# A change to a kernel

A Trainium2 kernel in Tile. Each change is traced through the code before it is run; then its result is given, and at the end why.

## The kernel

This version passes the check below. Parts that the changes do not touch are left out, as marked.

~~~python
import math
from contextlib import ExitStack
import concourse.bass as bass
import concourse.tile as tile
from concourse import bass_utils, mybir
from concourse._compat import with_exitstack
from concourse.masks import make_identity
F32 = mybir.dt.float32
F32R = mybir.dt.float32r
BF16 = mybir.dt.bfloat16
I32 = mybir.dt.int32
AF = mybir.ActivationFunctionType
ALU = mybir.AluOpType
AX = mybir.AxisListType
P = 128
T = 512
NT = T // P
DM = 256
NH0, HD0, CH = 16, 16, 64
NE, HF, TOPK = 8, 128, 2
DI, NS = 512, 16
NDI = DI // P
NHL, DH = 8, 64
HID = NHL * DH
# ... lines 25 to 34 stand in the diff
    B = a["x"].shape[0]
    N = B * NT
    MT = -(-(N * TOPK + NE - 1) // MG) * MG
    nc.scalar.preload_act_table_set("natural_log_exp_and_others")
    const = ctx.enter_context(tc.tile_pool(name="const", bufs=1))
    psum = {}
    dram = ctx.enter_context(tc.tile_pool(name="dram", bufs=1, space=bass.MemoryType.DRAM))
    def one(name, pool="one"):
        return psum[pool].tile([P, 512], F32, tag=pool, name=name)
    def two(name):
        return psum["two"].tile([P, 1024], F32, tag="two", name=name)
    def psum_pools(scope, layer, **banks):
        for k, n in banks.items():
            psum[k] = scope.enter_context(
                tc.tile_pool(name=f"ps_{k}{layer}", bufs=n, space=bass.MemoryType.PSUM)
            )
    def per_seq(tag, shape):
# ... lines 52 to 58 stand in the diff
    xr_d = per_seq("xr_d", [P, NT, DM])
# ... lines 60 to 67 stand in the diff
    sc_d = dram.tile([2 * B, T], F32, tag="sc_d", name="sc_d")
    s16 = const.tile([2 * B, T], F32, tag="s16", name="s16")
    cc = const.tile([P, B, NT, 1 + 2 * NS], F32, tag="cc", name="cc")
    cvals = (1e-6, 1e-5, math.log(HD0 ** -0.5), math.log(1.0 / (HD0 * HD0)))
    cst4 = const.tile([P, len(cvals)], F32, tag="cst4", name="cst4")
    for i, v in enumerate(cvals):
        nc.gpsimd.memset(cst4[:, i : i + 1], v)
    eps6, eps5, lnq, lnq2 = (cst4[:, i : i + 1] for i in range(len(cvals)))
    def split(hi, lo, src):
        nc.scalar.copy(hi, src)
        nc.vector.tensor_tensor(lo, src, hi, ALU.subtract)
    def mm3(ps, lhs, rhs, n=2):
        terms = [(h, l, k) for k in range(n) for h, l in ((0, 0), (0, 1), (1, 0))]
        for i, (h, l, k) in enumerate(terms):
            nc.tensor.matmul(ps, lhsT=lhs(h, k), rhs=rhs(l, k), start=(i == 0), stop=(i == len(terms) - 1))
# ... lines 83 to 96 left out
    def norm_stats(pool, src, tag):
# ... lines 98 to 102 left out
        rs = pool.tile([P, NT], F32, tag=f"{tag}_rs", name=f"{tag}_rs")
        nc.scalar.activation(rs, mv[:, :, 1], AF.Ln, bias=eps5)
        nc.scalar.activation(rs, rs, AF.Exp, scale=-0.5)
        return mv, rs
    def sigmoid(dst, src):
        nc.scalar.activation(dst, src, AF.Exp, scale=-1.0)
        nc.vector.tensor_scalar(dst, dst, SAT, None, ALU.min)
        nc.scalar.activation(dst, dst, AF.Ln, bias=1.0)
        nc.scalar.activation(dst, dst, AF.Exp, scale=-1.0)
    def transposed(name, src):
        for k in range(2):
            pt = one(f"{name}_{k}")
            for j in range(NT):
                nc.tensor.transpose(pt[:, j * P : (j + 1) * P], src[:, j, k * P : (k + 1) * P], ident)
            yield k, pt
    def run(streams):
        streams = [[0.0, s] for s in streams]
        while streams:
            s = min(streams, key=lambda s: s[0])
            f = next(s[1], None)
            if f is None:
# ... lines 124 to 129 stand in the diff
        wk = l0.enter_context(tc.tile_pool(name="l0w", bufs=2))
        big = l0.enter_context(tc.tile_pool(name="l0b", bufs=1))
        gates_scope = ExitStack()
        gp = gates_scope.enter_context(tc.tile_pool(name="l0g", bufs=2))
        stage = lambda n, name: gp.tile([P, n], F32, tag="stage", name=name)
        wgate = load_split("wgate", cst, stage)
        wqk = load_split("wqk", cst, stage)
        wvg = load_split("wvg", cst, stage)
        wo = load("wo", cst)
# ... lines 139 to 147 stand in the diff
            out=lblk, in_=lblk, pattern=[[-1, P]], compare_op=ALU.is_gt, fill=0.0, base=0, channel_multiplier=1
        )
        nc.gpsimd.memset(lblk[CH:P, 0:CH], 0.0)
        upper = cst.tile([P, P], F32, tag="upper", name="upper")
        nc.gpsimd.memset(upper, 1.0)
        nc.gpsimd.affine_select(
            out=upper, in_=upper, pattern=[[1, P]], compare_op=ALU.is_ge, fill=0.0, base=0, channel_multiplier=-1
        )
# ... lines 156 to 168 stand in the diff
        nc.vector.memset(onesb, 1.0)
        cones = cst.tile([P, 2], F32, tag="cones", name="cones")
        nc.gpsimd.memset(cones, 0.0)
        nc.gpsimd.memset(cones[0:CH, 0:1], 1.0)
        nc.gpsimd.memset(cones[CH:P, 1:2], 1.0)
        hmask = cst.tile([P, 8], F32, tag="hmask", name="hmask")
        nc.gpsimd.memset(hmask, 1.0)
        nc.gpsimd.affine_select(
            out=hmask, in_=hmask, pattern=[[-HD0, 8]], compare_op=ALU.is_ge, fill=0.0, base=0, channel_multiplier=1
        )
        nc.gpsimd.affine_select(
            out=hmask, in_=hmask, pattern=[[HD0, 8]], compare_op=ALU.is_ge, fill=0.0, base=HD0 - 1,
            channel_multiplier=-1,
        )
# ... lines 183 to 188 stand in the diff
        rows = cst.tile([P, TOPK, N], I32, tag="rows", name="rows")
# ... lines 190 to 207 stand in the diff
            nc.sync.dma_start(out=xnT_d[b], in_=xT.bitcast(F32))
            pg = one(f"pg{b}")
            mm3(pg[0 : NH0 + NE, :], lambda h, k: wgate[:, h, k, :], lambda h, k: xT[:, h, k, :])
            gT = gp.tile([NH0 + NE, T], F32, tag="gT", name=f"gT{b}")
            nc.scalar.copy(gT, pg[0 : NH0 + NE, :])
            pgt = one(f"pgt{b}")
            for j in range(NT):
                nc.tensor.transpose(
                    pgt[:, j * 24 : (j + 1) * 24], gT[:, j * P : (j + 1) * P], ident[0 : NH0 + NE, 0 : NH0 + NE]
# ... lines 217 to 227 left out
        def dispatch():
            with tc.tile_pool(name="disp", bufs=1) as dp:
                def small(shape, name, dt=F32):
                    return dp.tile(shape, dt, tag=name, name=name)
# ... lines 232 to 264 left out
                inc = small([P, NE, N], "inc")
# ... lines 266 to 269 left out
                i128 = small([P, N], "i128")
                nc.gpsimd.iota(i128, [[P, N]], base=0, channel_multiplier=0, allow_small_or_imprecise_dtypes=True)
                cmp = small([P, NE, N], "cmp")
                nc.vector.tensor_tensor(
                    cmp, inc[:, :, N - 1 : N].to_broadcast([P, NE, N]), i128[:, None, :].to_broadcast([P, NE, N]),
                    ALU.is_gt,
                )
                nt = small([P, NE], "nt")
                nc.vector.tensor_reduce(nt, cmp, AX.X, ALU.add)
                ends = small([P, NE], "ends")
                nc.vector.tensor_tensor_scan(ends, cont[:, 0, 1 : 1 + NE], nt, 0.0, ALU.mult, ALU.add)
# ... lines 281 to 291 stand in the diff
                nc.vector.tensor_scalar(sel, sel, -far, far, ALU.mult, ALU.add)
                nc.vector.tensor_tensor(pos, pos, sel, ALU.add)
                nc.vector.tensor_reduce(rowf[:, 0, :], pos, AX.X, ALU.min)
                nc.vector.tensor_copy(rows, rowf)
                for i in range(TOPK):
                    nc.vector.tensor_tensor(
                        ex, pos, rowf[:, i, :, None].to_broadcast([P, N, NE]), ALU.is_equal
                    )
                    nc.vector.tensor_tensor(ex, ex, sp[:, :, 0:NE], ALU.mult)
                    nc.vector.tensor_reduce(gates[:, i, :], ex, AX.X, ALU.add)
                it = small([P, MT], "it")
                nc.gpsimd.iota(it, [[1, MT]], base=0, channel_multiplier=0, allow_small_or_imprecise_dtypes=True)
                big_ = small([P, MT, NE], "big_")
                nc.vector.tensor_tensor(
                    big_, it[:, :, None].to_broadcast([P, MT, NE]), ends[:, None, :].to_broadcast([P, MT, NE]),
                    ALU.is_ge,
# ... lines 308 to 325 stand in the diff
                    )
                    apart(ins, "scatter")
        def apart(ins, key):
            tc.declare_no_dep(ins.ins, group=key, reason="rows of their own")
            tc.add_to_no_dep_group(key, ins.ins)
        def experts(g, mp):
            xs = mp.tile([P, MG, DM], F32, tag="xsr", name=f"xsr{g}")
            r0 = g * MG * P
            nc.sync.dma_start(out=xs, in_=xs_d[r0 : r0 + MG * P, :].rearrange("(q p) d -> p q d", p=P))
            ws = []
            for q in range(MG):
                i = g * MG + q
                w = mp.tile([P, 6 * HF], F32, tag="we", name=f"we{i}", bufs=2 * MG)
                nc.gpsimd.indirect_dma_start(
                    out=w, out_offset=None, in_=a["we"],
                    in_offset=bass.IndirectOffsetOnAxis(ap=wrow[:, i : i + 1], axis=0),
                )
                ws.append(w)
            xT = mp.tile([P, 2, T], F32, tag="xsT", name=f"xsT{g}")
# ... lines 345 to 368 left out
            ins = nc.sync.dma_start(out=ys_d[r0 : r0 + MG * P, :].rearrange("(q p) d -> p q d", p=P), in_=ys)
            apart(ins, "experts")
        def retention(b):
            xT = wk.tile([P, 2, 2, T], F32R, tag="xT", name=f"rxT{b}")
# ... lines 373 to 375 left out
            gtb = gt[:, b * NT : (b + 1) * NT, :]
# ... lines 377 to 381 left out
            nc.tensor.matmul(pd[:, 64:128], lhsT=ublk, rhs=gtf, start=True, stop=True)
            for j in range(NT):
                for hf in range(2):
                    o = 128 + (j * 2 + hf) * 2
                    nc.tensor.matmul(
                        pd[:, o : o + 2],
                        lhsT=gtrep[:, j, hf * 8 : (hf + 1) * 8, :].rearrange("p h d -> p (h d)"),
                        rhs=cones, start=True, stop=True,
                    )
            ed = wk.tile([P, 144], F32, tag="ed", name=f"ed{b}")
# ... lines 392 to 397 stand in the diff
                pp = one(f"pqk{b}_{i}", "proj")
                mm3(pp, lambda h, k: wqk[:, h, k, i * P : (i + 1) * P], lambda h, k: xT[:, h, k, :])
                nc.scalar.copy(dst[:, hf, :], pp)
            yield
            state = None
            for j in range(NT):
                n = f"{b}_{j}"
                j0 = j * P
                pvg, ptk = one(f"pvg{n}", "proj"), one(f"ptk{n}", "proj")
                mm3(pvg, lambda h, k: xT[:, h, k, j0 : j0 + P], lambda h, k: wvg[:, h, k, :])
                for i, src in enumerate((qT, kT)):
                    for hf in range(2):
                        o = (2 * i + hf) * P
                        nc.tensor.transpose(ptk[:, o : o + P], src[:, hf, j0 : j0 + P], ident)
                ssq = wk.tile([P, 3], F32, tag="ssq", name=f"ssq{n}")
                for i, src in enumerate((ptk[:, 0:DM], ptk[:, DM:512], pvg[:, 0:DM])):
# ... lines 414 to 429 stand in the diff
                kd = wk.tile([P, NH0, HD0], F32, tag="kd", name=f"kd{n}")
                nc.vector.tensor_tensor(
                    kd, ptk[:, DM:512].rearrange("p (h d) -> p h d", h=NH0),
# ... lines 433 to 477 stand in the diff
                    first = j == 0 and c == 0
                    if not first:
                        for hf in range(2):
                            nc.tensor.matmul(
                                po[cs, DM + hf * P : DM + (hf + 1) * P],
                                lhsT=qT[:, hf, j0 + c * CH : j0 + (c + 1) * CH],
                                rhs=state[:, hf, :], start=True, stop=True,
                            )
                    if not (j == NT - 1 and c == 1):
# ... lines 487 to 494 stand in the diff
                            new, pkv[:, 0:256].rearrange("p (f e) -> p f e", f=2),
                            bdm[:, None, :].to_broadcast([P, 2, P]), ALU.mult,
                        )
                        if not first:
                            for hf in range(2):
                                e = 128 + (j * 2 + hf) * 2 + c
                                nc.vector.scalar_tensor_tensor(
                                    new[:, hf, :], state[:, hf, :], ed[:, e : e + 1], new[:, hf, :],
                                    ALU.mult, ALU.add,
# ... lines 504 to 534 left out
        def finish(b, fp):
            x1 = fp.tile([P, NT, DM], F32, tag="x1", name=f"x1{b}", bufs=1)
            nc.sync.dma_start(out=x1, in_=xa_d[b])
            for j in range(NT):
                n = b * NT + j
                for i in range(TOPK):
                    ye = fp.tile([P, DM], F32, tag="ye", name=f"ye{n}_{i}", bufs=4)
                    nc.gpsimd.indirect_dma_start(
                        out=ye, out_offset=None, in_=ys_d,
                        in_offset=bass.IndirectOffsetOnAxis(ap=rows[:, i, n : n + 1], axis=0),
# ... lines 545 to 547 left out
            mv, rs = norm_stats(fp, x1, "ln1")
# ... lines 549 to 567 left out
            xT = fp.tile([P, 2, 2, T], F32R, tag="xn1T", name=f"xn1T{b}", bufs=1)
# ... lines 569 to 577 left out
            xd = fp.tile([P, NDI, T], F32, tag="xd", name=f"xd{b}", bufs=1)
# ... lines 579 to 600 left out
            ssm = fp.tile([1 + 2 * NS, T], F32, tag="ssm", name=f"ssm{b}", bufs=1)
            nc.scalar.copy(ssm, pss[0 : 1 + 2 * NS, :])
            nc.sync.dma_start(out=ssm_d[b], in_=ssm)
            dtb = fp.tile([P, T], F32, tag="dtb", name=f"dtb{b}", bufs=1)
            nc.sync.dma_start(out=dtb, in_=ssm_d[b][0:1, :].to_broadcast([P, T]))
            pc = one(f"pc{b}")
            for j in range(NT):
                nc.tensor.transpose(
                    pc[:, j * 33 : (j + 1) * 33], ssm[:, j * P : (j + 1) * P],
                    ident[0 : 1 + 2 * NS, 0 : 1 + 2 * NS],
# ... lines 611 to 633 stand in the diff
                e = fp.tile([P, T], F32, tag="e", name=f"e{b}_{i}")
                dl = fp.tile([P, T], F32, tag="dl", name=f"dl{b}_{i}")
                nc.scalar.activation(e, dtb, AF.Abs, **aff)
                nc.scalar.activation(e, e, AF.Exp, scale=-1.0)
                nc.scalar.activation(e, e, AF.Ln, bias=1.0)
                nc.scalar.activation(dl, dtb, AF.Relu, **aff)
                nc.vector.tensor_tensor(dl, dl, e, ALU.add)
                nc.sync.dma_start(out=delta_d[b][:, i, :], in_=dl)
                nc.vector.tensor_tensor(xd[:, i, :], xd[:, i, :], dl, ALU.mult)
            nc.sync.dma_start(out=u_d[b], in_=xd)
            yield
        lbias = cst.tile([P, 1], F32, tag="lbias", name="lbias")
        nc.vector.memset(lbias, 20.0 * math.log(2.0))
        for b in range(B):
            gate(b)
# ... lines 649 to 654 stand in the diff
              for g in range(MT // MG):
                experts(g, mp)
                yield 0.35 * (g + 1) / (MT // MG)
        def retention_stream():
            for b in range(B):
                for i, _ in enumerate(retention(b)):
                    yield (b + (i + 1) / 9) / B
        def finish_stream():
            yield 0.355
            fp = l0.enter_context(tc.tile_pool(name="l0f", bufs=2))
            for b in range(B):
                at = max(0.36 + 0.64 * b / B, (b + 1) / B + 1e-3)
# ... lines 667 to 670 left out
    R = 2 * B
    psum_pools(ctx, 1, one=2, score=2, flip=2, turn=2)
    cst = ctx.enter_context(tc.tile_pool(name="l1c", bufs=1))
    sp = ctx.enter_context(tc.tile_pool(name="l1s", bufs=1))
    up = ctx.enter_context(tc.tile_pool(name="l1u", bufs=2))
    aneg, wout, gl, gh = (load(k, cst) for k in ("alog", "wout", "gl", "gh"))
    nc.scalar.activation(aneg, aneg, AF.Exp)
    nc.vector.tensor_scalar(aneg, aneg, -1.0, None, ALU.mult)
    before = cst.tile([P, P], F32, tag="before", name="before")
    nc.gpsimd.memset(before, 1.0)
    nc.gpsimd.affine_select(
        out=before, in_=before, pattern=[[-1, P]], compare_op=ALU.is_gt, fill=0.0, base=0, channel_multiplier=1
    )
    das = []
    for i in range(2):
# ... lines 686 to 706 stand in the diff
        nc.gpsimd.affine_select(
            out=logk, in_=logk, pattern=[[0, 1]], compare_op=ALU.is_ge, fill=math.log(KQ), base=-B,
            channel_multiplier=1,
        )
        ca = cst.tile([R, 4], F32, tag="ca", name="ca")
        nsmax, ap, an, nmax = (ca[:, i : i + 1] for i in range(4))
        nc.vector.tensor_reduce(nsmax, s16, AX.X, ALU.max, negate=True)
        nc.vector.tensor_scalar(ap, logk, math.log(T), None, ALU.subtract)
        nc.vector.tensor_scalar(an, ap, -1.0, None, ALU.mult)
        for it in range(ITERS - 1):
            cx = cst.tile([R, T], F32, tag="cx", name=f"cx{it}", bufs=1)
            cs = up.tile([R, 1], F32, tag="cs", name=f"cs{it}")
# ... lines 719 to 722 left out
            nc.vector.tensor_scalar(ap, nmax, cs, logk, ALU.subtract, ALU.add)
            nc.vector.tensor_scalar(an, ap, -1.0, None, ALU.mult)
            yield (it + 1) / ITERS
        nc.vector.tensor_scalar(s16, s16, ap, 0.0, ALU.add, ALU.min)
        nc.scalar.activation(s16, s16, AF.Exp)
        nc.sync.dma_start(out=sc_d, in_=s16)
        psc = one("pscol")
        for j in range(NT):
            nc.tensor.transpose(psc[:, j * R : (j + 1) * R], s16[:, j * P : (j + 1) * P], ident[0:R, 0:R])
        nc.vector.tensor_copy(scol.rearrange("p j r -> p (j r)"), psc[:, 0 : NT * R])
# ... lines 733 to 786 stand in the diff
        nc.sync.dma_start(out=xT.bitcast(F32), in_=xrT_d[b])
        qT = ap.tile([P, NHL // 2, T], F32, tag="qT", name=f"lqT{b}")
        kT = ap.tile([P, NHL // 2, T], F32, tag="kT", name=f"lkT{b}")
        v = ap.tile([P, NT, HID], F32, tag="v", name=f"lv{b}")
        for i in range(NHL // 2):
            for dst, w, sc in ((qT, wql, DH ** -0.5), (kT, wkvl, 1.0)):
                pp = one(f"lpp{b}_{i}")
                mm3(pp, lambda h, k: w[:, h, k, i * P : (i + 1) * P], lambda h, k: xT[:, h, k, :])
                nc.scalar.activation(dst[:, i, :], pp, AF.Copy, scale=sc)
            yield at(0.05 * (i + 1))
        for j in range(NT):
            pv = one(f"lpv{b}_{j}")
# ... lines 799 to 805 stand in the diff
            pSs = [one(f"lps{n}_{r}", "score") for r in range(2)]
            for i in range(NHL // 2):
                for r in range(2):
                    rs = slice(r * DH, (r + 1) * DH)
                    nc.tensor.matmul(
                        pSs[r][:, i * P : (i + 1) * P], lhsT=qT[rs, i, js], rhs=kT[rs, i, js],
# ... lines 812 to 831 left out
            po = one(f"lpav{n}")
            for i in range(NHL // 2):
                for r in range(2):
                    c = (2 * i + r) * DH
                    nc.tensor.matmul(
                        po[r * DH : (r + 1) * DH, i * P : (i + 1) * P], lhsT=v[:, j, c : c + DH],
                        rhs=pnT[:, r, i, :], start=True, stop=True,
                    )
            oT = ap.tile([P, NHL // 2, P], F32, tag="oT", name=f"loT{n}", bufs=2)
            nc.scalar.copy(oT.rearrange("p i t -> p (i t)"), po)
            pl = one(f"lpl{b}_{j}")
            for i in range(NHL // 2):
# ... lines 844 to 852 stand in the diff
        row = ap.tile([P, T], F32, tag="row", name=f"row{b}")
        nc.sync.dma_start(out=row, in_=sc_d[b : b + 1, :].to_broadcast([P, T]))
        xr = ap.tile([P, NT, DM], F32, tag="res", name=f"hxr{b}")
        nc.sync.dma_start(out=xr, in_=xr_d[b])
        xT = ap.tile([P, 2, 2, T], F32R, tag="xrT", name=f"hxT{b}")
        nc.sync.dma_start(out=xT.bitcast(F32), in_=xrT_d[b])
# ... lines 859 to 879 left out
        for j in range(NT):
            ins = nc.gpsimd.indirect_dma_start(
                out=xq_d, out_offset=bass.IndirectOffsetOnAxis(ap=idx[:, j : j + 1], axis=0), in_=xr[:, j, :],
                in_offset=None, bounds_check=NQ - 1, oob_is_err=False,
# ... lines 884 to 895 left out
        qT = ap.tile([P, NHL // 2, T], F32, tag="qT", name=f"hqT{b}")
        kT = ap.tile([P, NHL // 2, T], F32, tag="kT", name=f"hkT{b}")
# ... lines 898 to 912 left out
        for i in range(NHL // 2):
            pTs = []
            for r in range(2):
                n = f"{b}_{i}_{r}"
                rs = slice(r * DH, (r + 1) * DH)
# ... lines 918 to 937 left out
            po = one(f"hpav{b}_{i}")
# ... lines 939 to 947 left out
        for s in range(2):
# ... lines 949 to 954 left out
            nc.scalar.copy(rout[:, s, :], pr[:, 0:DM])
        rout_d = dram.tile([NQ, DM], F32, tag=f"rout{b}", name=f"rout_d{b}")
        nc.sync.dma_start(out=rout_d.rearrange("(s p) d -> p s d", p=P), in_=rout)
        g = ap.tile([P, NT, DM], F32, tag="res", name=f"g{b}")
        nc.gpsimd.memset(g, 0.0)
        for j in range(NT):
            nc.gpsimd.indirect_dma_start(
                out=g[:, j, :], out_offset=None, in_=rout_d,
# ... lines 963 to 975 stand in the diff
            stage = lambda n, name: ap.tile([P, n], F32, tag="pnTh", name=name, bufs=2)
# ... lines 977 to 988 stand in the diff
    run([descent_stream(), ssm_stream(), attention_stream()])
def _layout(i):
    import numpy as np
    def rows(w):
        w = np.asarray(w)
# ... lines 994 to 996 left out
    up = [np.asarray(i[f"L0_ffn_{n}"]).reshape(NE, 2, P, HF).transpose(0, 2, 1, 3).reshape(NE * P, 2 * HF)
# ... lines 998 to 1040 left out
~~~

## The check

Each version is built for the chip and then run in the instruction-level simulator with its race detector on. The run must end, and the outputs must be finite and agree with the reference within bounds. A version can fail by a data race, a semaphore race, a deadlock, NaN or inf, wrong values, a read of memory that it has not written, or a refusal by the build. The simulator fills memory that was never written with NaN and refuses most reads of bytes that still belong to an earlier tile. Tile gives a tile its slot at its first write; tiles of one tag take their slots in the order in which the code first writes them, while other ready work may be reordered; a deadlock over slots is found when the kernel is built. The race detector takes semaphore waits and drains, with what follows from them, as order. Queue order serves between TensorE's matmuls and transposes, except in the row-tile case below; on another engine it does not order a compute instruction's write after an earlier compute instruction's read, whatever the distance. It also counts as data races, when nothing orders them, two engines on one PSUM bank and 32-partition quadrant, reads included; two matmuls from different row tiles of one tiling mode into one bank and quadrant; and two Pool instructions in which different Q7 cores both read or both write the same 16 partitions, the cores being counted from each operand's start partition. A wait on an engine's compute instruction covers its earlier compute instructions. Most reads of SBUF or PSUM bytes last written under another tensor's name are refused, padding included.

## Change 1, to the kernel above

~~~diff
--- before.py
+++ after.py
@@ -25,10 +25,10 @@
 NQ = 256
 KQ, KKV = 288.0, 512.0
 ITERS = 50
-BIG = 30000.0
+BIG = 32768.0
 SAT = 1.0e18
 MG = 4
-HP = 3000
+LEAD = 0.7
 @with_exitstack
 def fused_blocks_kernel(ctx: ExitStack, tc: tile.TileContext, a: dict, out: bass.AP):
     nc = tc.nc
@@ -52,7 +52,7 @@
         return [dram.tile(shape, F32, tag=f"{tag}{b}", name=f"{tag}{b}") for b in range(B)]
     ident = const.tile([P, P], F32, tag="ident", name="ident")
     make_identity(nc, ident)
-    xn_d = per_seq("xn_d", [P, NT, DM])
+    bc_d = per_seq("bc_d", [NT, 2, 2, NH0, CH])
     xnT_d = per_seq("xnT_d", [P, 2, 2, T])
     xa_d = per_seq("xa_d", [P, NT, DM])
     x1_d = per_seq("x1_d", [P, NT, DM])
@@ -60,8 +60,8 @@
     xrT_d = per_seq("xrT_d", [P, 2, 2, T])
     u_d = per_seq("u_d", [P, NDI, T])
     delta_d = per_seq("delta_d", [P, NDI, T])
-    y0_d = per_seq("y0_d", [P, NT, DI])
-    sz_d = per_seq("sz_d", [P, NT, DI])
+    dx_d = per_seq("dx_d", [P, NDI, T])
+    sz_d = per_seq("sz_d", [P, NDI, T])
     ssm_d = per_seq("ssm_d", [1 + 2 * NS, T])
     xs_d = dram.tile([MT * P, DM], F32, tag="xs_d", name="xs_d")
     ys_d = dram.tile([MT * P, DM], F32, tag="ys_d", name="ys_d")
@@ -124,6 +124,7 @@
                 streams.remove(s)
             else:
                 s[0] = f
+                streams.append(streams.pop(streams.index(s)))
     with ExitStack() as l0:
         psum_pools(l0, 0, one=2, dec=2, proj=2, o=2)
         cst = l0.enter_context(tc.tile_pool(name="l0c", bufs=1))
@@ -139,9 +140,6 @@
         win = load_split("win", cst, stage)
         tok = load_split("tok", cst, stage)
         convw, convb, wx, wdt, bdt, dpar = (load(k, cst) for k in ("convw", "convb", "wx", "wdt", "bdt", "dpar"))
-        diag = cst.tile([P, NDI, P], F32, tag="diag", name="diag")
-        for i in range(NDI):
-            nc.vector.tensor_scalar(diag[:, i, :], ident, dpar[:, i : i + 1], None, ALU.mult)
         lblk = cst.tile([P, P], F32, tag="lblk", name="lblk")
         nc.gpsimd.memset(lblk, 1.0)
         nc.gpsimd.affine_select(
@@ -156,13 +154,31 @@
         ublk = cst.tile([P, P], F32, tag="ublk", name="ublk")
         nc.gpsimd.tensor_copy(ublk, upper)
         nc.gpsimd.memset(ublk[0:CH, CH:P], 0.0)
-        tri = cst.tile([P, CH], F32, tag="tri", name="tri")
-        nc.gpsimd.tensor_copy(tri[0:CH, :], ublk[0:CH, 0:CH])
-        nc.gpsimd.tensor_copy(tri[CH:P, :], ublk[CH:P, CH:P])
-        mbias = cst.tile([P, CH], BF16, tag="mbias", name="mbias")
-        nc.vector.tensor_scalar(mbias, tri, -1.0, BIG, ALU.add, ALU.mult)
-        identb = cst.tile([P, P], BF16, tag="identb", name="identb")
-        nc.vector.tensor_copy(identb, ident)
+        mbias = cst.tile([P, CH], F32, tag="mbias", name="mbias")
+        nc.vector.tensor_scalar(mbias[CH:P, :], ublk[CH:P, CH:P], -1.0, BIG, ALU.add, ALU.mult)
+        lefts, rights = [], []
+        pick = cst.tile([P, P], F32, tag="pick", name="pick")
+        nc.gpsimd.memset(pick[32:CH, :], 0.0)
+        for c in range(2):
+            cs = slice(c * CH, (c + 1) * CH)
+            nc.vector.tensor_copy(pick[CH:P, cs], ident[CH:P, CH:P])
+            nc.vector.tensor_scalar(
+                pick[0:32, cs], ident[0:32, 16 + c : 17 + c].to_broadcast([32, CH]), ident[0:32, 18 + c : 19 + c],
+                None, ALU.add,
+            )
+        for i in range(2):
+            lt = cst.tile([P, NT, P], F32R, tag=f"left{i}", name=f"left{i}")
+            nc.gpsimd.tensor_copy(lt, pick[:, None, :].to_broadcast([P, NT, P]))
+            rt = cst.tile([P, NH0, CH], F32R, tag=f"right{i}", name=f"right{i}")
+            nc.gpsimd.tensor_scalar(
+                rt[0:CH], ident[0:CH, 0:NH0, None].to_broadcast([CH, NH0, CH]), -1.0, None, ALU.mult
+            )
+            nc.vector.tensor_scalar(
+                rt[32:CH], ident[32:CH, 32 : 32 + NH0, None].to_broadcast([32, NH0, CH]), -1.0, None, ALU.mult
+            )
+            nc.gpsimd.tensor_copy(rt[CH:P], mbias[CH:P, None, :].to_broadcast([CH, NH0, CH]))
+            lefts.append(lt)
+            rights.append(rt)
         ahead = cst.tile([P, P], BF16, tag="ahead", name="ahead")
         nc.vector.tensor_tensor(ahead, upper, ident, ALU.subtract)
         onesb = cst.tile([P, P], BF16, tag="onesb", name="onesb")
@@ -183,6 +199,8 @@
         bdmask = cst.tile([P, 8, HD0], F32, tag="bdmask", name="bdmask")
         nc.gpsimd.tensor_copy(bdmask, hmask[:, :, None].to_broadcast([P, 8, HD0]))
         bdm = bdmask.rearrange("p h e -> p (h e)")
+        qmask = cst.tile([P, 4], F32, tag="qmask", name="qmask")
+        nc.vector.tensor_tensor(qmask, hmask[:, 0:4], hmask[:, 4:8], ALU.add)
         gall = cst.tile([P, N, NH0 + NE], F32, tag="gall", name="gall")
         gt = cst.tile([P, N, NH0], F32, tag="gt", name="gt")
         gates = cst.tile([P, TOPK, N], F32, tag="gates", name="gates")
@@ -190,18 +208,17 @@
         wrow = cst.tile([P, MT], I32, tag="wrow", name="wrow")
         zero = cst.tile([P, DM], F32, tag="zero", name="zero")
         nc.gpsimd.memset(zero, 0.0)
-        nc.scalar.dma_start(
-            out=xs_d.rearrange("(t p) d -> p t d", p=P), in_=zero[:, None, :].to_broadcast([P, MT, DM])
-        )
+        pads = cst.tile([P, 2 * NE], I32, tag="pads", name="pads")
+        xns = []
         def gate(b):
-            xb = gp.tile([P, NT, DM], F32, tag="xb", name=f"xb{b}")
+            xb = gp.tile([P, NT, DM], F32, tag="xb", name=f"xb{b}", bufs=B)
+            xns.append(xb)
             nc.sync.dma_start(out=xb, in_=a["x"][b].rearrange("(j p) d -> p j d", p=P))
             mv, rs = norm_stats(gp, xb, "ln0")
             for j in range(NT):
                 nc.vector.tensor_scalar(
                     xb[:, j, :], xb[:, j, :], mv[:, j, 0:1], rs[:, j : j + 1], ALU.subtract, ALU.mult
                 )
-            nc.sync.dma_start(out=xn_d[b], in_=xb)
             xT = wk.tile([P, 2, 2, T], F32R, tag="xT", name=f"gxT{b}")
             for k, pt in transposed(f"xnTp{b}", xb):
                 split(xT[:, 0, k, :], xT[:, 1, k, :], pt)
@@ -281,11 +298,25 @@
                 base = small([P, NE], "base")
                 nc.vector.tensor_tensor(base, ends, nt, ALU.subtract)
                 nc.vector.tensor_scalar(base, base, float(P), None, ALU.mult)
+                ip = small([P, 1], "ip")
+                nc.gpsimd.iota(ip, [[0, 1]], base=0, channel_multiplier=1, allow_small_or_imprecise_dtypes=True)
+                far = float(1 << 20)
+                pad = small([P, 2 * NE], "pad")
+                lim = small([P, NE], "lim")
+                nc.vector.tensor_tensor(pad[:, 0:NE], base, inc[:, :, N - 1], ALU.add)
+                nc.vector.tensor_scalar(pad[:, 0:NE], pad[:, 0:NE], ip, None, ALU.add)
+                nc.vector.tensor_scalar(lim, ends, float(P), None, ALU.mult)
+                nc.vector.tensor_tensor(lim, pad[:, 0:NE], lim, ALU.is_ge)
+                nc.vector.scalar_tensor_tensor(pad[:, 0:NE], lim, far, pad[:, 0:NE], ALU.mult, ALU.add)
+                nc.vector.tensor_scalar(
+                    pad[:, NE : 2 * NE], ends[:, NE - 1 : NE].to_broadcast([P, NE]), float(P), ip, ALU.mult, ALU.add
+                )
+                nc.vector.tensor_tensor(pad[:, NE : 2 * NE], pad[:, NE : 2 * NE], i128[:, 0:NE], ALU.add)
+                nc.vector.tensor_copy(pads, pad)
                 nc.vector.tensor_tensor(inc, inc, tot, ALU.subtract)
                 nc.vector.tensor_tensor(inc, inc, base[:, :, None].to_broadcast([P, NE, N]), ALU.add)
                 pos = small([P, N, NE], "pos")
                 nc.vector.tensor_tensor(pos, within, inc.rearrange("p e n -> p n e"), ALU.add)
-                far = float(1 << 20)
                 nc.vector.tensor_tensor(pos, pos, sel, ALU.mult)
                 rowf = small([P, TOPK, N], "rowf")
                 nc.vector.tensor_reduce(rowf[:, 1, :], pos, AX.X, ALU.max)
@@ -308,18 +339,21 @@
                 )
                 et = small([P, MT], "et")
                 nc.vector.tensor_reduce(et, big_, AX.X, ALU.add)
-                ip = small([P, 1], "ip")
-                nc.gpsimd.iota(ip, [[0, 1]], base=0, channel_multiplier=1, allow_small_or_imprecise_dtypes=True)
                 nc.vector.tensor_scalar(et, et, float(NE - 1), float(P), ALU.min, ALU.mult)
                 nc.vector.tensor_scalar(wrow, et, ip, None, ALU.add)
+        def fill():
+            for i in range(2 * NE):
+                ins = nc.gpsimd.indirect_dma_start(
+                    out=xs_d, out_offset=bass.IndirectOffsetOnAxis(ap=pads[:, i : i + 1], axis=0), in_=zero,
+                    in_offset=None, bounds_check=MT * P - 1, oob_is_err=False,
+                )
+                apart(ins, "scatter")
         def scatter(b):
-            xn = gp.tile([P, NT, DM], F32, tag="xb", name=f"sxn{b}")
-            nc.sync.dma_start(out=xn, in_=xn_d[b])
             for j in range(NT):
                 n = b * NT + j
                 for i in range(TOPK):
                     xs = gp.tile([P, DM], F32, tag="xs", name=f"xs{n}_{i}", bufs=4)
-                    nc.vector.tensor_scalar(xs, xn[:, j, :], gates[:, i, n : n + 1], None, ALU.mult)
+                    nc.vector.tensor_scalar(xs, xns[b][:, j, :], gates[:, i, n : n + 1], None, ALU.mult)
                     ins = nc.gpsimd.indirect_dma_start(
                         out=xs_d, out_offset=bass.IndirectOffsetOnAxis(ap=rows[:, i, n : n + 1], axis=0), in_=xs,
                         in_offset=None,
@@ -392,6 +426,21 @@
             nc.scalar.activation(ed, pd[:, 0:144], AF.Exp)
             ekd = ed[:, 0:64].rearrange("p (j h) -> p j h", j=NT)
             eqd = ed[:, 64:128].rearrange("p (j h) -> p j h", j=NT)
+            left = lefts[b % 2]
+            pb = one(f"pb{b}", "o")
+            for j in range(NT):
+                nc.tensor.matmul(
+                    pb[0:NH0, j * P : (j + 1) * P], lhsT=gtb[:, j, :], rhs=ublk, start=True, stop=True,
+                )
+            pbj = pb[0:NH0, :].rearrange("h (j t) -> h j t", j=NT)
+            nc.scalar.copy(left[0:NH0], pbj)
+            nc.vector.tensor_tensor(left[32 : 32 + NH0], pbj, left[0:NH0], ALU.subtract)
+            for i in range(2):
+                for c in range(2):
+                    nc.sync.dma_start(
+                        out=bc_d[b][:, i, c].rearrange("j h i -> h j i"),
+                        in_=left[32 * i : 32 * i + NH0, :, c * CH : (c + 1) * CH].bitcast(F32),
+                    )
             qT = wk.tile([P, 2, T], F32, tag="qT", name=f"rqT{b}", bufs=1)
             kT = wk.tile([P, 2, T], F32, tag="kT", name=f"rkT{b}", bufs=1)
             for i, (dst, hf) in enumerate(((qT, 0), (qT, 1), (kT, 0), (kT, 1))):
@@ -414,16 +463,14 @@
                     junk = wk.tile([P, DM], F32, tag="junk", name=f"junk{n}_{i}", bufs=1)
                     nc.scalar.activation(junk, src, AF.Square, accum_out=ssq[:, i : i + 1])
                 nc.scalar.activation(ssq, ssq, AF.Ln, scale=1.0 / DM, bias=eps6)
-                rr = wk.tile([P, 6], F32, tag="rr", name=f"rr{n}")
-                rv, rq2, rqb, rvc = rr[:, 0:1], rr[:, 1:2], rr[:, 2:3], rr[:, 4:6]
+                rr = wk.tile([P, 4], F32, tag="rr", name=f"rr{n}")
+                rv, rq2, rqb = rr[:, 0:1], rr[:, 1:2], rr[:, 2:3]
                 nc.vector.tensor_tensor(rv, ssq[:, 1:2], ssq[:, 2:3], ALU.add)
                 nc.scalar.activation(rv, rv, AF.Exp, scale=-0.5)
                 nc.scalar.activation(rq2, ssq[:, 0:1], AF.Exp, scale=-1.0, bias=lnq2)
                 nc.vector.tensor_scalar(rqb, ssq[:, 0:1], -0.5, lnq, ALU.mult, ALU.add)
-                nc.vector.tensor_scalar(rvc, cones, rv, None, ALU.mult)
-                vz = wk.tile([P, 2, DM], F32, tag="vz", name=f"vz{n}")
-                for c in range(2):
-                    nc.scalar.activation(vz[:, c, :], pvg[:, 0:DM], AF.Copy, scale=rvc[:, c : c + 1])
+                v = wk.tile([P, DM], F32, tag="v", name=f"rv{n}")
+                nc.scalar.activation(v, pvg[:, 0:DM], AF.Copy, scale=rv)
                 sg = wk.tile([P, DM], F32, tag="sg", name=f"sg{n}")
                 sigmoid(sg, pvg[:, DM:512])
                 nc.vector.tensor_tensor(sg, sg, pvg[:, DM:512], ALU.mult)
@@ -433,45 +480,47 @@
                     ekd[:, j, :, None].to_broadcast([P, NH0, HD0]), ALU.mult,
                 )
                 kdf = kd.rearrange("p h d -> p (h d)")
-                rg = wk.tile([P, NH0, CH], F32, tag="rg", name=f"rg{n}", bufs=1)
-                nc.gpsimd.tensor_tensor(
-                    rg, gtb[:, j, :, None].to_broadcast([P, NH0, CH]),
-                    tri[:, None, :].to_broadcast([P, NH0, CH]), ALU.mult,
+                right = rights[j % 2]
+                nc.sync.dma_start(
+                    out=right[16:20].rearrange("k h i -> k (h i)").bitcast(F32),
+                    in_=bc_d[b][j].rearrange("l c h i -> (l c) (h i)"),
                 )
                 dec = wk.tile([P, NH0, CH], F32, tag="dec", name=f"dec{n}")
                 decf = dec.rearrange("p h i -> p (h i)")
-                for hf in range(2):
-                    pdec = one(f"pdec{n}_{hf}", "dec")
-                    o = pdec.rearrange("p (h i) -> p h i", h=8)
-                    nc.tensor.matmul(o, lhsT=lblk, rhs=rg[:, hf * 8 : (hf + 1) * 8, :], start=True, stop=False)
+                for r in range(2):
+                    pdec = one(f"pdec{n}_{r}", "dec")
                     nc.tensor.matmul(
-                        o, lhsT=identb, rhs=mbias[:, None, :].to_broadcast([P, 8, CH]), start=False, stop=True
-                    )
-                    nc.scalar.activation(decf[:, hf * 512 : (hf + 1) * 512], pdec, AF.Exp)
-                qbd = wk.tile([P, 2, 8, P], F32, tag="qbd", name=f"qbd{n}")
+                        pdec.rearrange("p (f n) -> p f n", f=2), lhsT=left[:, j, :],
+                        rhs=right.rearrange("k (f r q) i -> k r f (q i)", f=2, r=2)[:, r], start=True, stop=True,
+                    )
+                    nc.scalar.activation(decf[:, r * 512 : (r + 1) * 512], pdec, AF.Exp)
+                qbd = wk.tile([P, 2, 4, P], F32, tag="qbd", name=f"qbd{n}")
                 nc.gpsimd.tensor_tensor(
-                    qbd, qT[:, :, None, j0 : j0 + P].to_broadcast([P, 2, 8, P]),
-                    hmask[:, None, :, None].to_broadcast([P, 2, 8, P]), ALU.mult,
-                )
-                for hf in range(2):
-                    pat = one(f"pat{n}_{hf}", "dec")
+                    qbd, qT[:, :, None, j0 : j0 + P].to_broadcast([P, 2, 4, P]),
+                    qmask[:, None, :, None].to_broadcast([P, 2, 4, P]), ALU.mult,
+                )
+                pats = [one(f"pat{n}_{r}", "dec") for r in range(2)]
+                for f in range(2):
                     for c in range(2):
                         cs = slice(c * CH, (c + 1) * CH)
-                        nc.tensor.matmul(
-                            pat[cs, :].rearrange("p (h i) -> p h i", h=8),
-                            lhsT=kT[:, hf, j0 + c * CH : j0 + (c + 1) * CH], rhs=qbd[:, hf, :, cs], start=True,
-                            stop=True,
-                        )
-                    dh = decf[:, hf * 512 : (hf + 1) * 512]
-                    nc.vector.tensor_tensor(dh, dh, pat, ALU.mult)
+                        for r in range(2):
+                            rs = slice(r * CH, (r + 1) * CH)
+                            nc.tensor.matmul(
+                                pats[r][cs, f * 256 : (f + 1) * 256].rearrange("p (q i) -> p q i", q=4),
+                                lhsT=kT[rs, f, j0 + c * CH : j0 + (c + 1) * CH], rhs=qbd[rs, f, :, cs], start=True,
+                                stop=True,
+                            )
+                for r in range(2):
+                    dh = decf[:, r * 512 : (r + 1) * 512]
+                    nc.vector.tensor_tensor(dh, dh, pats[r], ALU.mult)
                 yield
                 po = one(f"po{n}", "o")
                 for h in range(NH0):
                     for c in range(2):
                         cs = slice(c * CH, (c + 1) * CH)
                         nc.tensor.matmul(
-                            po[cs, h * HD0 : (h + 1) * HD0], lhsT=dec[:, h, :],
-                            rhs=vz[:, c, h * HD0 : (h + 1) * HD0], start=True, stop=True,
+                            po[cs, h * HD0 : (h + 1) * HD0], lhsT=dec[cs, h // 4 % 2 * 8 + h // 8 * 4 + h % 4, :],
+                            rhs=v[cs, h * HD0 : (h + 1) * HD0], start=True, stop=True,
                         )
                 for c in range(2):
                     cs = slice(c * CH, (c + 1) * CH)
@@ -487,8 +536,8 @@
                         pkv = one(f"pkv{n}_{c}", "o")
                         for hf in range(2):
                             nc.tensor.matmul(
-                                pkv[:, hf * P : (hf + 1) * P], lhsT=kdf[:, hf * P : (hf + 1) * P],
-                                rhs=vz[:, c, hf * P : (hf + 1) * P], start=True, stop=True,
+                                pkv[:, hf * P : (hf + 1) * P], lhsT=kdf[cs, hf * P : (hf + 1) * P],
+                                rhs=v[cs, hf * P : (hf + 1) * P], start=True, stop=True,
                             )
                         new = wk.tile([P, 2, P], F32, tag="state", name=f"state{n}_{c}", bufs=3)
                         nc.vector.tensor_tensor(
@@ -611,23 +660,18 @@
                 )
             nc.vector.tensor_copy(cc[:, b].rearrange("p j s -> p (j s)"), pc[:, 0 : NT * 33])
             yield
-            for j in range(NT):
-                n = f"{b}_{j}"
-                pdx = one(f"pdx{n}")
-                for i in range(NDI):
-                    nc.tensor.matmul(
-                        pdx[:, i * P : (i + 1) * P], lhsT=xd[:, i, j * P : (j + 1) * P], rhs=diag[:, i, :],
-                        start=True, stop=True,
-                    )
-                y0 = fp.tile([P, DI], F32, tag="y0", name=f"y0{n}")
-                nc.scalar.copy(y0, pdx)
-                nc.sync.dma_start(out=y0_d[b][:, j, :], in_=y0)
+            for i in range(NDI):
+                n = f"{b}_{i}"
+                dx = fp.tile([P, T], F32, tag="dx", name=f"dx{n}")
+                nc.scalar.activation(dx, xd[:, i, :], AF.Copy, scale=dpar[:, i : i + 1])
+                nc.sync.dma_start(out=dx_d[b][:, i, :], in_=dx)
                 pz = one(f"pz{n}")
-                mm3(pz, lambda h, k: xT[:, h, k, j * P : (j + 1) * P], lambda h, k: win[:, h, k, DI : 2 * DI])
-                sz = fp.tile([P, DI], F32, tag="sz", name=f"sz{n}")
+                c = DI + i * P
+                mm3(pz, lambda h, k: win[:, h, k, c : c + P], lambda h, k: xT[:, h, k, :])
+                sz = fp.tile([P, T], F32, tag="sz", name=f"sz{n}")
                 sigmoid(sz, pz)
                 nc.vector.tensor_tensor(sz, sz, pz, ALU.mult)
-                nc.sync.dma_start(out=sz_d[b][:, j, :], in_=sz)
+                nc.sync.dma_start(out=sz_d[b][:, i, :], in_=sz)
                 yield
             for i in range(NDI):
                 aff = dict(scale=wdt[:, i : i + 1], bias=bdt[:, i : i + 1])
@@ -649,6 +693,7 @@
         dispatch()
         for b in range(B):
             scatter(b)
+        fill()
         gates_scope.close()
         def expert_stream():
             with tc.tile_pool(name="l0m", bufs=2) as mp:
@@ -686,21 +731,22 @@
         da = sp.tile([P, NDI, T], F32, tag=f"da{i}", name=f"da{i}")
         nc.gpsimd.memset(da[:, :, 0:1], 0.0)
         das.append(da)
+    sums = list(x1_d)
+    added = [0] * B
+    def take(b, pool, name, **kw):
+        acc = pool.tile([P, NT, DM], F32, name=name, **kw)
+        nc.sync.dma_start(out=acc, in_=sums[b])
+        sums[b] = None
+        return acc
+    def give(b, acc):
+        added[b] += 1
+        if added[b] == 3:
+            nc.sync.dma_start(out=out[b].rearrange("(j p) d -> p j d", p=P), in_=acc)
+        else:
+            sums[b] = dram.tile([P, NT, DM], F32, tag=f"sum{b}_{added[b]}", name=f"sum{b}_{added[b]}")
+            nc.sync.dma_start(out=sums[b], in_=acc)
     scol = cst.tile([P, NT, R], F32, tag="scol", name="scol")
     ssel = cst.tile([P, NT, R], F32, tag="ssel", name="ssel")
-    sums = [[x1_d[b]] for b in range(B)]
-    def contribute(b, add):
-        n = f"{b}_{len(sums[b])}"
-        acc = up.tile([P, NT, DM], F32, tag="acc", name=f"acc{n}", bufs=1)
-        nc.sync.dma_start(out=acc, in_=sums[b][-1])
-        for j in range(NT):
-            add(j, acc[:, j, :])
-        if len(sums[b]) == 3:
-            nc.sync.dma_start(out=out[b].rearrange("(j p) d -> p j d", p=P), in_=acc)
-        else:
-            o = dram.tile([P, NT, DM], F32, tag=f"sum{n}", name=f"sum{n}")
-            nc.sync.dma_start(out=o, in_=acc)
-            sums[b].append(o)
     def descent():
         logk = cst.tile([R, 1], F32, tag="logk", name="logk")
         nc.gpsimd.memset(logk, math.log(KKV))
@@ -733,54 +779,73 @@
         nc.vector.tensor_scalar(ssel, scol, -1.0, 1.0, ALU.mult, ALU.add)
         nc.vector.tensor_tensor(ssel, ssel, scol, ALU.add)
         yield 1.0
-    def state_space(b):
-        at = lambda f: (b + f) / B
+    def scan_load(b):
         u = sp.tile([P, NDI, T], F32, tag="u", name=f"u{b}", bufs=2)
         nc.sync.dma_start(out=u, in_=u_d[b])
         delta = sp.tile([P, NDI, T], F32, tag="delta", name=f"delta{b}", bufs=2)
         nc.sync.dma_start(out=delta, in_=delta_d[b])
         y = sp.tile([P, NT, DI], F32, tag="y", name=f"y{b}", bufs=2)
-        nc.sync.dma_start(out=y, in_=y0_d[b])
-        for s in range(NS):
-          with tc.high_priority(offset=HP):
-            n = f"{b}_{s}"
-            bt = up.tile([P, T], F32, tag="bt", name=f"bt{n}", bufs=2)
-            nc.sync.dma_start(out=bt, in_=ssm_d[b][1 + s : 2 + s, :].to_broadcast([P, T]))
-            da = das[s % 2]
+        return u, delta, y
+    def scan_state(b, s, u, delta, y):
+        n = f"{b}_{s}"
+        bt = up.tile([P, T], F32, tag="bt", name=f"bt{n}", bufs=2)
+        nc.sync.dma_start(out=bt, in_=ssm_d[b][1 + s : 2 + s, :].to_broadcast([P, T]))
+        da = das[s % 2]
+        for i in range(NDI):
+            nc.scalar.activation(da[:, i, 1:T], delta[:, i, 1:T], AF.Exp, scale=aneg[:, i, s : s + 1])
+        hb = up.tile([P, NDI, T], F32, tag="hb", name=f"hb{n}")
+        nc.gpsimd.tensor_tensor(hb, u, bt[:, None, :].to_broadcast([P, NDI, T]), ALU.mult)
+        hf = hb.rearrange("p i t -> p (i t)")
+        nc.vector.tensor_tensor_scan(hf, da.rearrange("p i t -> p (i t)"), hf, 0.0, ALU.mult, ALU.add)
+        for j in range(NT):
+            ph = one(f"ph{n}_{j}", "turn")
             for i in range(NDI):
-                nc.scalar.activation(
-                    da[:, i, 1:T], delta[:, i, 1:T], AF.Exp, scale=aneg[:, i, s : s + 1]
-                )
-            hb = up.tile([P, NDI, T], F32, tag="hb", name=f"hb{n}")
-            nc.gpsimd.tensor_tensor(hb, u, bt[:, None, :].to_broadcast([P, NDI, T]), ALU.mult)
-            hf = hb.rearrange("p i t -> p (i t)")
-            nc.vector.tensor_tensor_scan(hf, da.rearrange("p i t -> p (i t)"), hf, 0.0, ALU.mult, ALU.add)
+                nc.tensor.transpose(ph[:, i * P : (i + 1) * P], hb[:, i, j * P : (j + 1) * P], ident)
+            c = cc[:, b, j, 1 + NS + s : 2 + NS + s]
+            if s:
+                nc.vector.scalar_tensor_tensor(y[:, j, :], ph, c, y[:, j, :], ALU.mult, ALU.add)
+            else:
+                nc.vector.tensor_scalar(y[:, j, :], ph, c, None, ALU.mult)
+    def scan_end(b, y):
+        while sums[b] is None:
+            yield
+        xl = take(b, up, f"xl{b}", tag="xl", bufs=1)
+        for i in range(NDI):
+            n = f"{b}_{i}"
+            dx, sz = (up.tile([P, T], F32, tag="ep", name=f"{k}l{n}", bufs=2) for k in ("dx", "sz"))
+            nc.sync.dma_start(out=dx, in_=dx_d[b][:, i, :])
+            nc.sync.dma_start(out=sz, in_=sz_d[b][:, i, :])
+            pt = one(f"pyt{n}", "turn").rearrange("p (j t) -> p j t", j=NT)
+            yi = y[:, :, i * P : (i + 1) * P]
             for j in range(NT):
-                ph = one(f"ph{n}_{j}", "turn")
-                for i in range(NDI):
-                    nc.tensor.transpose(ph[:, i * P : (i + 1) * P], hb[:, i, j * P : (j + 1) * P], ident)
-                nc.vector.scalar_tensor_tensor(
-                    y[:, j, :], ph, cc[:, b, j, 1 + NS + s : 2 + NS + s], y[:, j, :], ALU.mult, ALU.add
-                )
-            yield at(0.06 * (s + 1))
-        def add(j, acc):
-            n = f"{b}_{j}"
-            sz = up.tile([P, DI], F32, tag="sz", name=f"szl{n}")
-            nc.sync.dma_start(out=sz, in_=sz_d[b][:, j, :])
-            nc.vector.tensor_tensor(y[:, j, :], y[:, j, :], sz, ALU.mult)
-            pt = one(f"pyt{n}", "turn")
-            for i in range(NDI):
-                nc.tensor.transpose(pt[:, i * P : (i + 1) * P], y[:, j, i * P : (i + 1) * P], ident)
-            yT = up.tile([P, NDI, P], F32, tag="yT", name=f"yT{n}")
-            nc.scalar.copy(yT.rearrange("p i t -> p (i t)"), pt)
+                nc.tensor.transpose(pt[:, j, :], yi[:, j, :], ident)
+            nc.vector.tensor_tensor(yi, pt, dx.rearrange("p (j t) -> p j t", j=NT), ALU.add)
+            nc.gpsimd.tensor_tensor(yi, yi, sz.rearrange("p (j t) -> p j t", j=NT), ALU.mult)
+            yield
+        for j in range(NT):
             pf = one(f"pf{b}_{j}", "turn")
             for i in range(NDI):
                 nc.tensor.matmul(
-                    pf[:, 0:DM], lhsT=yT[:, i, :], rhs=wout[:, i, :], start=(i == 0), stop=(i == NDI - 1)
-                )
-            nc.vector.tensor_tensor(acc, acc, pf[:, 0:DM], ALU.add)
-        contribute(b, add)
-        yield at(1.0)
+                    pf[:, 0:DM], lhsT=y[:, j, i * P : (i + 1) * P], rhs=wout[:, i, :], start=(i == 0),
+                    stop=(i == NDI - 1),
+                )
+            nc.vector.tensor_tensor(xl[:, j, :], pf[:, 0:DM], xl[:, j, :], ALU.add)
+            yield
+        give(b, xl)
+    def ssm_stream():
+        ends = iter(())
+        tiles = scan_load(0)
+        for b in range(B):
+            for s in range(NS):
+                scan_state(b, s, *tiles)
+                if s == NS // 2 and b + 1 < B:
+                    ahead = scan_load(b + 1)
+                next(ends, None)
+                yield (b + (s + 1) / NS) / B
+            ends = scan_end(b, tiles[2])
+            tiles = ahead
+        for _ in ends:
+            yield math.inf
     def light(b, wp, ap, wql, wkvl, wol):
         at = lambda f: (b + f) / B
         xT = ap.tile([P, 2, 2, T], F32R, tag="xrT", name=f"lxT{b}")
@@ -799,7 +864,9 @@
             mm3(pv, lambda h, k: xT[:, h, k, j * P : (j + 1) * P], lambda h, k: wkvl[:, h, k, HID : 2 * HID])
             nc.scalar.copy(v[:, j, :], pv)
         yield at(0.25)
-        res = ap.tile([P, NT, DM], F32, tag="res", name=f"lres{b}")
+        while sums[b] is None:
+            yield math.inf
+        res = take(b, ap, f"lres{b}", tag="res")
         for j in range(NT):
             n = f"{b}_{j}"
             js = slice(j * P, (j + 1) * P)
@@ -844,9 +911,9 @@
                 nc.tensor.matmul(
                     pl[:, 0:DM], lhsT=oT[:, i, :], rhs=wol[:, i, :], start=(i == 0), stop=(i == NHL // 2 - 1)
                 )
-            nc.scalar.copy(res[:, j, :], pl[:, 0:DM])
+            nc.vector.tensor_tensor(res[:, j, :], pl[:, 0:DM], res[:, j, :], ALU.add)
             yield at(0.25 + 0.18 * (j + 1))
-        contribute(b, lambda j, acc: nc.vector.tensor_tensor(acc, acc, res[:, j, :], ALU.add))
+        give(b, res)
         yield at(1.0)
     def heavy(b, wp, ap, wqh, wkh, wvh, woh):
         at = lambda f: (b + f) / B
@@ -963,13 +1030,15 @@
                 in_offset=bass.IndirectOffsetOnAxis(ap=idx[:, j : j + 1], axis=0), bounds_check=NQ - 1,
                 oob_is_err=False,
             )
-        def add(j, acc):
-            nc.vector.scalar_tensor_tensor(acc, g[:, j, :], ssel[:, j, b : b + 1], acc, ALU.mult, ALU.add)
-        contribute(b, add)
+        while sums[b] is None:
+            yield math.inf
+        acc = take(b, ap, f"acc{b}", tag="acc")
+        for j in range(NT):
+            nc.vector.scalar_tensor_tensor(
+                acc[:, j, :], g[:, j, :], ssel[:, j, b : b + 1], acc[:, j, :], ALU.mult, ALU.add
+            )
+        give(b, acc)
         yield at(1.0)
-    def ssm_stream():
-        for b in range(B):
-            yield from state_space(b)
     def attention_stream():
         ap = ctx.enter_context(tc.tile_pool(name="l1a", bufs=1))
         with tc.tile_pool(name="l1l", bufs=1) as wp:
@@ -977,12 +1046,12 @@
             ws = load_split("wql", wp, stage, gl), load_split("wkvl", wp, stage, gl), load("wol", wp)
             for b in range(B):
                 for f in light(b, wp, ap, *ws):
-                    yield f * 0.45
+                    yield f * 0.45 * LEAD
         with tc.tile_pool(name="l1h", bufs=1) as wp:
             ws = [load_split(k, wp, stage, gh) for k in ("wqh", "wkh", "wvh")] + [load("woh", wp)]
             for b in range(B):
                 for f in heavy(b, wp, ap, *ws):
-                    yield 0.45 + f * 0.55
+                    yield (0.45 + f * 0.55) * LEAD
     def descent_stream():
         for f in descent():
             yield f * 0.35
~~~

### Trace

**Step 1. The diff, hunk by hunk.**
- Constants: `BIG` becomes 32768, `HP` goes, `LEAD = 0.7` arrives.
- DRAM: `xn_d` and `y0_d` go; `bc_d` and `dx_d` arrive; `sz_d` is reshaped.
- `run`: a resumed stream moves to the end of the list, so ties rotate.
- Layer 0 constants: `diag`, `tri`, `identb` go; `pick`, `left0/1`, `right0/1`, `qmask`, `pads` arrive.
- `gate`/`scatter`: `xb` is kept with `bufs=B` through `xns`.
- `dispatch`/`fill`: zero rows go to `xs_d` by sixteen scatters instead of one whole DMA.
- `retention`: decay becomes one F32R product of `left` and `right`; `pats`, `po` and `pkv` use 64-row tiles; `vz` becomes `v`.
- `finish`: `dx` and `sz` are stored channel-major.
- Layer 1: `take`/`give` replace `contribute`; the scan is split into `scan_load`, `scan_state`, `scan_end`; attention yields are multiplied by `LEAD`.

**Step 2. Does the decay product give the old exponent?** `pick` has ones in rows 16+c and 18+c for the columns of chunk c, an identity in rows 64 to 127 for each chunk, and zero in rows 20 to 63. Rows 0 to 15 of `left` take the cumulative gate sums; rows 32 to 47 take their rounding remainder. `right` holds -1 on its head in rows 0 to 15 and 32 to 47. Rows 16 to 19 come from `bc_d[b][j]` as `(l c)`, so hi for c=0,1 and then lo for c=0,1, matching 16+c and 18+c. The sum is -b[t] + b[i] + mask, with the mask at 0 for i >= t. Rows 16 to 19 are loaded before the matmul reads them, and every other row has a writer. The arithmetic stands.

**Step 3. Do the row tiles share a bank and quadrant?** In `pats`, row tile r writes only `pats[r]`, so the two row tiles have different banks. In `po`, row tile c writes `po[cs]`: c=0 reaches quadrants 0 and 1, c=1 reaches 2 and 3. The state matmuls into `po` use 128 rows, another tiling mode. Each `pkv` is its own tile. The Trainium skill names different row tiles in one bank and quadrant as the collision, and none occurs here. Indices: for h=5, `h // 4 % 2 * 8 + h // 8 * 4 + h % 4` is 9, which is r=1, f=0, q=1; `pdec` stores the same order. Since `qmask` gives p//16 mod 4, `qbd[rs, f, q]` selects head 8f+4r+q. This agrees.

**Step 4. Is every row of `xs_d` written?** For expert e, `pad` runs from base + count for 128 rows, and those at or beyond `ends*P` are pushed past 2^20 and skipped. The tail covers 8 tiles after the last end. N = 4B gives `MT` = 8B + 8, and ends is at least 2N = 8B, so at most 8 tiles remain. Scattered rows and filled rows are disjoint, which fits `apart(ins, "scatter")`. `i128[:, 0:NE]` needs N >= 8, hence B >= 2; B is not printed. Nothing else is open here.

**Step 5. Can `scan_end` be dropped unfinished?** It needs 9 `next` calls to run through to `give`, and 16 are made per following sequence, unless `sums[b]` is None for long. `light(b)` holds it between keys 0.315(b+0.25)/B and 0.315(b+0.97)/B, well before (b+1)/B. `heavy` has no yield between `take` and `give`. If `heavy` finds None it yields inf and waits for the scan stream, which ends. No loss follows.

**Step 6. Do the scaled keys keep the streams' emission order?** The streams meet through data: `descent` writes `nc.sync.dma_start(out=sc_d, in_=s16)` and `heavy` reads `in_=sc_d[b : b + 1, :].to_broadcast([P, T])`. Tile derives dependencies from the order in which the code issues instructions, and `run` decides that order by the smallest key. Is the write issued first?

Before the change, the last light yield was 1.0 * 0.45 = 0.45, and the end of `descent` had key 0.35. At key 0.45 attention could not resume until descent had passed 0.35, so `sc_d` was written.

After the change the last light yield is `yield f * 0.45 * LEAD` with f = 1.0, which is 0.315. Descent keys are (it+1)/50 * 0.35:
- first trip, it=0: 0.007;
- it=44: 0.315;
- it=45: 0.322;
- last trip, it=48: 0.343.

Only the resumption after 0.343 issues the write of `sc_d`, before `yield 1.0` gives 0.35.

**Step 7. Running the loop around key 0.315.** Attention stands at 0.315. Descent is advanced only while it is the minimum, so it halts at 0.315 or at 0.322. The tie at it=44, with rounding or rotation, can move it by one trip, to 0.322 at most. Attention is then smaller than 0.322 and is picked once the scan stream's key is also past it. Four or more trips remain before `sc_d` is written.

Could attention be parked at inf before this? Only if `light` found `sums[b]` None, and step 5 shows `scan_end(b)` starts at (b+1)/B, later than that light's take.

On resumption the light loop ends, the weights are loaded, and `heavy(0)` starts. The diff context shows its first lines: `at = lambda f: (b + f) / B`, then the `row` tile, then the DMA from `sc_d`. No yield and no test stands between. The earlier `while sums[b] is None` tests concern other buffers.

**Step 8. Does anything else write `sc_d` earlier?** It is `dram.tile([2 * B, T], F32, tag="sc_d", name="sc_d")`, and the only printed write is the one in `descent` after its loop. The read is therefore issued with no earlier writer; the later write can only be ordered after it. Whatever the scheduler does, row 0 of `sc_d` holds bytes never written, which the simulator fills with NaN. `scol` and `ssel` have the same late writer; the lines of `heavy` that make `idx` are left out.

**Step 9. Remaining places.** `take`, `give` and the channel-major `dx`/`sz` agree in shape, because DI = T = 512. The `y` tile is first written at s=0 by `tensor_scalar`. SBUF in layer 0 falls: `qbd`, `rg`, `vz` and `diag` give back more than `left` and `right` take, at B=2.

**Step 10. Weighing.** One fault is found, and it holds on every schedule because it lies in trace order: `heavy(0)` reads `sc_d` before `descent` has issued its write, since 0.315 is less than 0.343. The likely report is a read of never-written memory. A build-time complaint or stuck slot over a tile read before its first write is less likely, and NaN downstream would come later still.

Verdict before the run: it reads memory that it has not written, or goes out of bounds (chance of passing: 5 in 100).

### Result

The version produced NaN or inf.

~~~text
NonfiniteError: sc_d_156 has 65536 nan elements, 100%
~~~

## Trying a fix

Steps 6 to 8 found this fault. The name `sc_d` in `sc_d_156` is the tile that `descent` writes, and 65536 is 128 * 512, the broadcast `row` load in `heavy`. All of it is NaN because attention resumes at 0.315, before descent passes 0.343.

~~~diff
--- before.py
+++ after.py
@@ -1055,5 +1055,5 @@
     def descent_stream():
         for f in descent():
-            yield f * 0.35
+            yield f * 0.35 * LEAD
     run([descent_stream(), ssm_stream(), attention_stream()])
 def _layout(i):
~~~

Descent's last loop key becomes 0.2401 and its final key 0.245, both below 0.315. The writes of `sc_d`, `scol` and `ssel` are thus issued before `heavy(0)`, and the old ratio of 0.35 to 0.45 returns. No tile or byte is added. The risk is a fault in the large rewrite that the early NaN hid; the trace found none. Chance of passing: 77 in 100.

The patched version passed the check.

The run confirms that the patched version passes the check; it was not run on a chip. The patch cures the fault: the `sc_d` write is issued first and Tile orders the load after it. It gives up the old spread of descent over the scan stream, since descent now ends at key 0.245, not 0.35. Attention keeps its lead. The order still rests on keys.

## Why change 1 failed

The rule comes from the code: `run` always resumes the stream with the smallest key, and Tile derives dependencies from the order in which the instructions are written. A load issued before any write of its buffer has no writer to wait for.

In the original kernel the unscaled key 0.45 protected the load, since descent had to pass 0.35 first.

A chip would be harmed too (not run): the load would take whatever the buffer held, since nothing makes it wait for the later write.

The trace in hindsight. The real cause was reached; steps 6 to 8 decided it.

Step 10 is false in "The likely report is a read of never-written memory", and the verdict names that same wrong report, with NaN ranked last: the unwritten read surfaced as the NaN check.

Step 7 is false in "Four or more trips remain": at its own limit of 0.322 (it=45), only it=46, 47 and 48 remain, three trips. The conclusion survives.

Step 7 also misplaces its evidence: the diff context of `heavy` ends at `at = lambda f: (b + f) / B`, and the `row` tile and its load stand in the kernel listing. Step 9 is false in "because DI = T = 512": the shapes agree because `NDI * P` is `DI` and `NT * P` is `T`. Neither slip touches the cause.

The patched version keeps the decay, padding and `take`/`give` changes of steps 2 to 5, and they pass the check together. The late `scol` and `ssel` of step 8 are cured by the same key.

To carry over. When a change alters the progress keys of streams merged by smallest key, recompute the last key before each cross-stream write and the key at which its reader resumes; where no test such as `while sums[b] is None` holds the reader back, the writer's must come first.
